# A change to a kernel

A Trainium2 kernel in raw Bass for eight cores. Each change is traced through the code before it is run; then its result is given, and at the end why.

## The inputs

From the reference program:

~~~python
kernel_name = 'mk_perceiver_d2_seqx_r2_b8dc39'
~~~

The reference program's inputs, by name, type and shape, before any split over the cores:

~~~text
x: float32 [4, 128, 512]
ctx_1024: float32 [4, 2048, 512]
mask_1_bf0: bool [1]
L0_xattn_W1: float32 [512, 512]
L0_xattn_b1: float32 [512]
L0_xattn_W2: float32 [512, 512]
L0_xattn_b2: float32 [512]
L0_xattn_W3: float32 [512, 512]
L0_attn_beta: float32 [16]
L0_attn_Wq: float32 [512, 512]
L0_attn_bq: float32 [512]
L0_attn_Wk: float32 [512, 512]
L0_attn_bk: float32 [512]
L0_attn_Wv: float32 [512, 512]
L0_attn_bv: float32 [512]
L0_attn_Wo: float32 [512, 512]
L0_attn_bo: float32 [512]
L0_ffn_Wg: float32 [8, 512]
L0_ffn_W1: float32 [8, 1024, 512]
L0_ffn_W2: float32 [8, 1024, 512]
L0_ffn_W3: float32 [8, 512, 1024]
L1_xattn_Wq: float32 [512, 512]
L1_xattn_Wk: float32 [512, 512]
L1_xattn_Wv: float32 [512, 512]
L1_xattn_Wo: float32 [512, 512]
L1_attn_W_qkv: float32 [3072, 512]
L1_attn_b_qkv: float32 [3072]
L1_attn_W_o: float32 [512, 1024]
L1_attn_b_o: float32 [512]
L1_ffn_w1: float32 [2048, 512]
L1_ffn_b1: float32 [2048]
L1_ffn_w2: float32 [512, 2048]
L1_ffn_b2: float32 [512]
~~~

## The kernel

This version passes the check below. Parts that the changes do not touch are left out, as marked.

~~~python
from contextlib import ExitStack
import concourse.bass as bass
from concourse import mybir
from concourse.alu_op_type import AluOpType as ALU
ACT = mybir.ActivationFunctionType
AX = mybir.AxisListType.X
F32 = mybir.dt.float32
F32R = mybir.dt.float32r
BF16 = mybir.dt.bfloat16
NCORES = 8
P = 128
D = 512
KC = D // P
NB = 4
OWN = NB - 1
SK = 2048
CH = 512
NCH = SK // CH
HC = CH // 2
NHC = SK // HC
# ... lines 21 to 35 left out
def build(nc, a, out, stages=LAST):
    ctx = ExitStack()
    with ctx:
        def sb(name, shape, dt=F32):
            return ctx.enter_context(nc.sbuf_tensor(name, shape, dt))
        def sem(name):
            return ctx.enter_context(nc.semaphore(name))
# ... lines 43 to 45 left out
        Y = sb("Y", [P, NB, D])
# ... lines 47 to 52 left out
        ident = sb("ident", [P, P])
        identb = sb("identb", [P, P], BF16)
        caus = sb("caus", [P, P])
        ones = sb("ones", [P, P])
# ... lines 57 to 62 left out
        bcol = sb("bcol", [P, 32])
        seen = sb("seen", [P, NB])
        side = sb("side", [P, 2])
        PS = ctx.enter_context(nc.psum_tensor("PS", [P, 8 * 512], F32))
        def bank(i, n=1):
            return PS[:, 512 * i:512 * (i + n)]
        def ar(kb, n):
            return AR[:, kb * KB:(kb + n) * KB]
        def tl(kb, n):
            return TL[:, kb * KB:(kb + n) * KB]
        def v3(ap, n):
            return ap.rearrange("p (a n) -> p a n", a=n)
        def rr(kb, n):
            return RR[:, kb * KB:(kb + n) * KB]
        def arr(kb, n):
            return ARR[:, (kb - 40) * KB:(kb - 40 + n) * KB]
        b1c, b2c = bcol[:, 0:4], bcol[:, 4:8]
        bqc, bkc = bcol[:, 8:16], bcol[:, 16:24]
        XT = v3(tl(0, 8), KC)
        BI = tl(8, 8)
        x_own, y_own = X[:, OWN, :], Y[:, OWN, :]
        own = slice(OWN, OWN + 1)
        a_ct = [ar(k, 8).rearrange("p (h k n) -> p h k n", h=2, k=KC) for k in (0, 8, 16, 96)]
        NRAW, NSPL, NFH = 3, 4, 6
        a_cn = [v3(x, 4) for x in (ar(24, 8), ar(32, 8), tl(0, 8))]
        a_nh = [v3(arr(k, 4), 2) for k in (48, 64, 104, 112)]
        a_nl = [v3(arr(k + 4, 4), 2) for k in (48, 64, 104, 112)]
        a_wa, a_wb = v3(ar(56, 8), KC), v3(ar(64, 8), KC)
        a_p = ar(72, 8)
# ... lines 92 to 105 stand in the diff
        a_ch = [v3(rr(16 + 8 * i, 4), KC) for i in range(NHR)]
        a_cl = [v3(rr(20 + 8 * i, 4), KC) for i in range(NHR)]
        a_qb = sb("a_qb", [P, NB])
        a_mx = sb("a_mx", [P, 2 * NB])
        a_m = sb("a_m", [P, NB])
        a_bias = sb("a_bias", [P, NB])
        a_rs = sb("a_rs", [P, 2 * NB])
        a_ri = sb("a_ri", [P, 2 * NB])
        b_w = [v3(ar(k, 8), KC) for k in (0, 8, 16, 96)]
        b_zf, b_s1, b_s2, b_s3 = ar(48, 10), ar(58, 10), ar(68, 10), ar(78, 10)
        b_z = v3(b_zf, NB + 1)
        b_pr = v3(b_s1[:, D:(NB + 1) * D], NB)
        b_beta = sb("b_beta", [P, 2 * H0])
# ... lines 119 to 217 left out
        x_landed = [sem(f"x_landed{i}") for i in range(2)]
# ... lines 219 to 222 left out
        ln_done = sem("ln_done")
        ln_turned = sem("ln_turned")
# ... lines 225 to 229 left out
        aw_landed = [sem(f"a_w{i}_landed") for i in range(2)]
        ab_landed = sem("a_b_landed")
        act_landed = [sem(f"a_ct{i}_landed") for i in range(4)]
        acn_landed = [sem(f"a_cn{i}_landed") for i in range(NRAW)]
        a_nhd = sem("a_cn_hi_done")
        a_nld = sem("a_cn_lo_done")
# ... lines 236 to 247 stand in the diff
        a_s = sem("a_s")
        a_nb = sem("a_nb")
# ... lines 250 to 345 left out
        block = ctx.enter_context(nc.Block())
        @block.sync
# ... lines 348 to 357 stand in the diff
                    sp.wait_ge(a_cld, 2 * (n - NCH + 1))
                sp.dma_start(a_ct[c], a["ctx_t"][n]).then_inc(act_landed[c], 16)
            def a_load_n(b, c):
                m = NCH * b + c
                if m >= NRAW:
                    ob, oc = divmod(m - NRAW, NCH)
                    if oc < NCH - 1:
                        sp.wait_ge(a_nld, NFH * ob + 2 * oc + 2)
# ... lines 366 to 372 stand in the diff
                a_load_n(0, c)
            for c in range(NCH):
                a_load_t(1, c)
            for b in range(NB):
# ... lines 377 to 381 left out
                a_load_n(b, 3)
                if b + 1 < NB:
# ... lines 384 to 390 stand in the diff
                    sp.dma_start(b_beta[:, 0:H0], a["beta"].partition_broadcast(P)).then_inc(bb_landed, 16)
                    sp.dma_start(seen[:, :], a["seen"]).then_inc(bb_landed, 16)
                    sp.dma_start(side[:, :], a["side"]).then_inc(bb_landed, 16)
                    sp.dma_start(c_wg[:, :, :], a["wgt"]).then_inc(cg_landed, 16)
            if stages >= 2:
                sp.wait_ge(a_cld, NHC * NB)
# ... lines 397 to 425 left out
            if stages >= 4:
# ... lines 427 to 433 left out
                sp.wait_ge(d_cld, NHC)
# ... lines 435 to 460 left out
        def _(pool):
            pool.memset(ident[:, :], 0.0).then_inc(const_step, 1)
            pool.memset(caus[:, :], 0.0).then_inc(const_step, 1)
            pool.memset(ones[:, :], 1.0).then_inc(const_ready, 1)
# ... lines 465 to 472 left out
            pool.tensor_copy(identb[:, :], ident[:, :]).then_inc(const_ready, 1)
# ... lines 474 to 493 left out
        def _(pe):
            def turn(n, ts):
                for t in ts:
                    pe.wait_ge(ln_done, NB * n + t + 1)
                    for c in range(KC):
                        last = pe.transpose(bank(c)[:, P * t:P * (t + 1)], Y[:, t, P * c:P * (c + 1)], ident[:, :])
                last.then_inc(ln_turned, 1)
            def turn_own(n, b):
                pe.wait_ge(ln_done, 2 * NB + n + 1)
                for c in range(KC):
                    last = pe.transpose(bank(b)[:, P * c:P * (c + 1)], y_own[:, P * c:P * (c + 1)], ident[:, :])
                last.then_inc(ln_turned, 1)
            def keep_clock(i, n):
                for _ in range(n):
                    pe.matmul(bank(i)[:, 0:P], ident[:, :], ident[:, :], start=True, stop=True)
            def gemm(dst, lhs, rhs, k):
                for i in range(k):
                    last = pe.matmul(dst, lhs(i), rhs(i), start=(i == 0), stop=(i == k - 1))
                return last
            def three(dst, k, lh, ll, rh, rl, split=None):
                for i in range(k):
                    if split is not None:
                        pe.wait_ge(a_lod, split + i + 1)
                    pe.matmul(dst, lh(i), rh(i), start=(i == 0), stop=False)
                    pe.matmul(dst, lh(i), rl(i), start=False, stop=False)
                    last = pe.matmul(dst, ll(i), rh(i), start=False, stop=(i == k - 1))
# ... lines 520 to 551 stand in the diff
                        three(bank(c)[:, HC * h:HC * (h + 1)], KC, lambda i: a_qh[:, i, tk], lambda i: a_ql[:, i, tk],
                              lambda i: a_ch[n % NHR][:, i, :], lambda i: a_cl[n % NHR][:, i, :]).then_inc(a_s, 1)
            def a_turn(b):
                for g in range(4):
# ... lines 556 to 558 left out
                    elif b and g == 0:
                        pe.wait_ge(a_phd, 4 * b)
                    elif b:
                        pe.wait_ge(a_pld, 3 * (b - 1) + g + 1)
                    for j in range(4):
                        last = pe.transpose(bank(ATB[g])[:, P * j:P * (j + 1)],
# ... lines 565 to 571 stand in the diff
                    pe.wait_ge(a_pld, 3 * b + j // 2 + 1)
                    pe.wait_ge(a_nld, NFH * b + j + 1)
# ... lines 574 to 581 left out
                pe.wait_ge(acn_landed[m % NRAW], 16 * (m // NRAW + 1))
                for i in range(4):
# ... lines 584 to 589 stand in the diff
                a_mix(b - 1)
                a_turn(b)
            def a_turn_out(ts):
                pe.wait_ge(a_o, ts[-1] + 1)
                for c in range(KC):
                    for t in ts:
                        last = pe.transpose(bank(c)[:, P * t:P * (t + 1)], a_ao[:, t, P * c:P * (c + 1)], ident[:, :])
                last.then_inc(o_turned, 1)
            def a_project(t, split=None):
                tk = slice(P * t, P * (t + 1))
                three(bank(AOB[t]), KC, lambda i: a_oh[:, i, tk], lambda i: a_ol[:, i, tk], lambda i: a_vh[:, i, :],
# ... lines 601 to 607 stand in the diff
            a_project(2)
            a_project(OWN, A_O + KC)
            if stages >= 2:
                turn(1, (0, 1))
            if stages >= 2:
                pe.wait_ge(xt_act, 1)
                for n, (m, t) in enumerate(B_ORDER):
                    if n == 2:
                        turn(1, (2, 3))
# ... lines 617 to 620 left out
                    gemm(bank(b_bank(m, t)), lambda i: XT[:, i, P * t:P * (t + 1)], lambda i: b_w[m][:, i, :], KC) \
# ... lines 622 to 635 left out
                gemm(bank(1), lambda i: XO[:, i, :], lambda i: b_w[3][:, i, :], KC).then_inc(proj_done, 1)
            if stages >= 3:
# ... lines 638 to 641 left out
                gemm(bank(6)[:, 0:NE], lambda i: XO[:, i, :], lambda i: c_wg[:, i, :], KC).then_inc(c_gate, 1)
# ... lines 643 to 679 left out
            if stages >= 4:
                c_out(NU - 2)
                def d_scores(i):
# ... lines 683 to 688 left out
                    for j in range(4):
                        rows = slice(DH0 * j, DH0 * (j + 1))
# ... lines 691 to 698 left out
                for n in range(NUN):
# ... lines 700 to 732 left out
                    if n == D_TOT and stages >= 5:
                        pe.wait_ge(d_uev, 8)
                        pe.wait_ge(q_abs, 2 * NA)
                        pe.matmul(bank(7)[:, 0:2 * NA], ones[:, :], q_sum[:, :], start=True, stop=True).then_inc(q_tot, 1)
# ... lines 737 to 742 left out
                def d_turned_scores(s):
# ... lines 744 to 759 left out
                    for k in range(4):
                        for j in range(4):
                            rows, keys = slice(DH0 * j, DH0 * (j + 1)), slice(CH * c + P * k, CH * c + P * (k + 1))
# ... lines 763 to 808 left out
            if stages >= 5:
# ... lines 810 to 822 left out
                for g in range(4):
                    for j in range(4):
                        h = e_head(g, j)
                        rows = slice(DH1 * (h % 2), DH1 * (h % 2) + DH1)
# ... lines 827 to 831 left out
                for f in range(2):
                    half = slice(D * f, D * (f + 1))
                    three(bank(5 + f), KC, lambda i: c_xh[:, i, :], lambda i: c_xl[:, i, :],
                          lambda i: e_vh[:, i, half], lambda i: e_vl[:, i, half]).then_inc(e_pj, 1)
# ... lines 836 to 875 left out
        def _(act):
            def copy(dst, src):
                return act.activation(dst, src, ACT.Copy)
            roots = [0]
            def take_root(t=own):
# ... lines 881 to 908 stand in the diff
                if n >= NHR:
                    act.wait_ge(a_s, n - NHR + 1)
                copy(a_ch[n % NHR], a_ct[c][:, n % 2, :, :]).then_inc(a_chd, 1)
# ... lines 912 to 914 left out
            def a_high_rows(n):
                m = NCH * (n // NFH) + n % NFH // 2
                act.wait_ge(acn_landed[m % NRAW], 16 * (m // NRAW + 1))
                if n >= NSPL:
# ... lines 919 to 935 stand in the diff
                    a_high(NHC * b + 5)
                    a_high_rows(NFH * (b - 1) + 0)
                    a_high(NHC * b + 6)
                    a_high_rows(NFH * (b - 1) + 1)
                    a_high(NHC * b + 7)
                    for j in range(2, NFH):
                        a_high_rows(NFH * (b - 1) + j)
                if b + 1 < NB:
# ... lines 944 to 950 stand in the diff
                if b:
                    act.wait_ge(a_t, 4 * b)
# ... lines 953 to 958 stand in the diff
                for g in range(4):
                    act.wait_ge(a_t, 4 * b + g + 1)
                    copy(a_ph[:, 4 * g:4 * g + 4, :] if g < 3 else a_pt, v3(bank(ATB[g]), 4)).then_inc(a_phd, 1)
            def a_high_out(n, ts):
                cols = slice(P * ts[0], P * (ts[-1] + 1))
                act.wait_ge(o_turned, n)
                for c in range(KC):
                    copy(a_oh[:, c, cols], bank(c)[:, cols]).then_inc(a_hid, 1)
# ... lines 967 to 973 left out
            if stages >= 2:
                take_root(slice(0, 2))
# ... lines 976 to 982 stand in the diff
                    cols = b_part(m)
                    act.wait_ge(b_zs, m + 1)
                    act.activation(b_s1[:, cols], b_zf[:, cols], ACT.Abs).then_inc(b_u, 1)
                    act.wait_ge(b_u, 2 * m + 1)
                    act.activation(b_s1[:, cols], b_s1[:, cols], ACT.Exp, scale=-1.0).then_inc(b_u, 1)
                    act.wait_ge(b_u, 2 * m + 2)
                    act.activation(b_s2[:, cols], b_s1[:, cols], ACT.Copy, bias=1.0).then_inc(b_w1p, 1)
                def b_log(m):
                    cols = b_part(m)
                    act.wait_ge(b_w1p, m + 1)
                    act.activation(b_s3[:, cols], b_s2[:, cols], ACT.Ln).then_inc(b_ln, 1)
# ... lines 994 to 996 left out
            if stages >= 3:
                def c_high(u):
# ... lines 999 to 1001 left out
                    copy(c_wh[u % NWS], c_w12[u % N12]).then_inc(c_hid, 1)
                def c_high_down(u):
# ... lines 1004 to 1006 left out
                    copy(c_3h[u % 2], c_w3[u % N3]).then_inc(c_3hd, 1)
                def c_high_gated(u):
# ... lines 1009 to 1011 left out
                    copy(c_gh[u % 2], v3(bank(2 + u % 2)[:, 0:HU], 2)).then_inc(c_ghd, 1)
                def d_high_weights(i):
                    act.wait_ge(w_landed[1 + i], W_D)
                    act.wait_ge(c_h, NU - 1 + i)
                    copy(d_wh[i], d_w[i]).then_inc(d_whd, 1)
                def d_high(n):
# ... lines 1018 to 1021 left out
                    copy(d_ch[n % 2], d_ct[c % 3][:, n % 2, :, :]).then_inc(d_chd, 1)
# ... lines 1023 to 1026 left out
                copy(c_xh, XO[:, :, :]).then_inc(c_xhd, 1)
# ... lines 1028 to 1048 left out
            if stages >= 4:
# ... lines 1050 to 1053 left out
                def d_shift(g):
                    act.wait_ge(d_mt, g + 1)
                    copy(d_mr[:, g, :], bank(7)[:, P * g:P * (g + 1)]).then_inc(d_mrd, 1)
                for n in range(NUN):
# ... lines 1058 to 1060 left out
                    if m:
                        copy(d_v[:, 2 * h + j, :], b).then_inc(d_uev, 1)
                    else:
                        copy(d_kt[:, 2 * j:2 * j + 2, HC * h:HC * (h + 1)], v3(b, 2)).then_inc(d_uev, 1)
# ... lines 1065 to 1069 left out
                    if n == NUN - 3:
                        copy(d_one, ones[:, :]).then_inc(d_oned, 1)
                    if n >= NUN - 2:
                        d_shift(n - NUN + 2)
                def d_weights(s):
# ... lines 1075 to 1078 left out
                    for half in range(2):
                        if half and s % NCH == 0 and s:
                            g = s // NCH - 1
                            act.wait_ge(d_mixed, 16 * (g + 1))
                            copy(d_xo[:, g, :], bank(6)[:, P * g:P * (g + 1)]).then_inc(d_ocd, 1)
                        act.activation(d_pt[s % NPT][:, 2 * half:2 * half + 2, :, :].rearrange("p j k n -> p (j k n)"),
                                       bank(d_pair(2 * s + half), 2), ACT.Exp, scale=float(DH0) ** -0.5).then_inc(d_exp, 1)
# ... lines 1086 to 1089 left out
            if stages >= 5:
                take_root()
                act.wait_ge(xo_done, 4)
                copy(c_xh, XO[:, :, :]).then_inc(c_xhd, 1)
                act.wait_ge(w_landed[2], W_E)
                for i in range(KC):
                    copy(e_vh[:, i, :], e_w[2][:, i, :]).then_inc(d_whd, 1)
# ... lines 1097 to 1101 left out
                copy(e_zt[:, 0:4, :], v3(bank(2), 4)).then_inc(e_zev, 1)
            if stages >= 6:
# ... lines 1104 to 1115 left out
                def f_take(f):
                    act.wait_ge(f_t, f + 1)
                    copy(f_ht[:, 4 * f:4 * f + 4, :], v3(bank(f).bitcast(BF16)[:, 0:D], 4)).then_inc(f_htd, 1)
# ... lines 1119 to 1124 left out
        def _(v):
# ... lines 1126 to 1143 left out
            def statistics(t):
                link(v.bn_stats(st[:, t, :], X[:, t, :]))
                link(v.bn_aggr(mv[:, t, :], st[:, t, :]))
            def layernorm(ts, rms=None):
                t = slice(ts[0], ts[-1] + 1)
                if rms is None:
                    root_of = v.tensor_scalar(rstd[:, t], mv[:, t, 1], 1e-5, 0.25, ALU.add, ALU.mult)
                else:
                    root_of = v.tensor_scalar(rstd[:, t], mv[:, t, 1], 0.25 * (1.0 + rms), 0.25 * rms * 1e-5,
                                              ALU.mult, ALU.add)
                inverse_root(root_of, t)
                for t in ts:
                    v.tensor_scalar(Y[:, t, :], X[:, t, :], mv[:, t, 0:1], rstd[:, t:t + 1],
                                    ALU.subtract, ALU.mult).then_inc(ln_done, 1)
            def take_own(turned, n, b):
                v.wait_ge(turned, n)
                v.tensor_copy(XO[:, :, :], v3(bank(b), KC)).then_inc(xo_done, 1)
            def add_own(n, b):
                v.wait_ge(proj_done, n)
                v.tensor_tensor(x_own, x_own, bank(b), ALU.add).then_inc(x_added, 1)
# ... lines 1164 to 1207 stand in the diff
                v.wait_ge(a_nhd, n + 1)
                v.tensor_tensor(a_nl[n % NSPL], a_cn[m % NRAW][:, 2 * (n % 2):2 * (n % 2) + 2, :],
                                a_nh[n % NSPL].bitcast(F32), ALU.subtract).then_inc(a_nld, 1)
            def a_take(b):
                link(v.tensor_tensor(a_ri[:, NB + b:NB + b + 1], a_rs[:, 2 * b:2 * b + 1],
                                     a_rs[:, 2 * b + 1:2 * b + 2], ALU.add))
                link(v.reciprocal(a_ri[:, b:b + 1], a_ri[:, NB + b:NB + b + 1]))
                v.wait_ge(a_pv, A_MIX * (b + 1))
                v.tensor_scalar(a_ao[:, b, :], bank(4), a_ri[:, b:b + 1], None, ALU.mult).then_inc(a_o, 1)
            def a_low_turned(b, g):
                ph = a_ph[:, 4 * g:4 * g + 4, :]
                v.wait_ge(a_phd, 4 * b + g + 1)
                v.tensor_tensor(a_pl[:, 4 * g:4 * g + 4, :], v3(bank(ATB[g]), 4), ph.bitcast(F32), ALU.subtract) \
                    .then_inc(a_pld, 1)
            for b in range(NB):
                if b:
                    a_low(NHC * b + 4)
                    a_low(NHC * b + 5)
                    a_low_rows(NFH * (b - 1) + 0)
                    a_low(NHC * b + 6)
                    a_low(NHC * b + 7)
                    for j in range(1, NSPL if b == OWN else NFH):
                        a_low_rows(NFH * (b - 1) + j)
                for f in range(2):
# ... lines 1232 to 1237 stand in the diff
                                ALU.subtract, ALU.mult).then_inc(a_nb, 1)
# ... lines 1239 to 1248 stand in the diff
                    a_take(OWN - 1)
                a_low_turned(b, 0)
                a_low_turned(b, 1)
                if b + 1 < NB:
                    a_low(NHC * (b + 1) + 2)
                a_low_turned(b, 2)
                if b + 1 < NB:
                    a_low(NHC * (b + 1) + 3)
# ... lines 1257 to 1259 left out
            def a_low_out(n, ts):
                cols = slice(P * ts[0], P * (ts[-1] + 1))
                for c in range(KC):
                    v.wait_ge(a_hid, A_O + n + c + 1)
                    v.tensor_tensor(a_ol[:, c, cols], bank(c)[:, cols], a_oh[:, c, cols].bitcast(F32), ALU.subtract) \
                        .then_inc(a_lod, 1)
            def a_add(t):
                v.wait_ge(proj_done, t + 1)
                v.tensor_tensor(X[:, t, :], X[:, t, :], bank(AOB[t]), ALU.add).then_inc(x_added, 1)
# ... lines 1269 to 1288 left out
            if stages >= 2:
                v.wait_ge(ln_done, 2 * NB)
                link(v.tensor_tensor(x_own, x_own, BI[:, 3 * D:4 * D], ALU.add))
                def b_add(i):
                    m, t = B_ORDER[i]
                    v.wait_ge(b_p, i + 1)
                    v.tensor_tensor(b_z[:, i, :], bank(b_bank(m, t)), BI[:, D * m:D * (m + 1)], ALU.add).then_inc(b_zq, 1)
                def b_scale(i, n):
# ... lines 1297 to 1299 left out
                    v.tensor_tensor(z4, z4, sc, ALU.mult).then_inc(b_zs, 1)
# ... lines 1301 to 1340 left out
                for t in range(NB):
                    v.wait_ge(b_p, NB + 1 + t + 1)
                    v.tensor_tensor(b_pr[:, t, :].rearrange("p (h d) -> p h d", h=H0),
                                    att[:, t, :].unsqueeze(2).broadcast_to([P, H0, DH0]),
                                    bank(b_bank(2, t)).rearrange("p (h d) -> p h d", h=H0), ALU.mult).then_inc(b_o, 1)
                def c_low(u):
                    v.wait_ge(c_hid, u + 1)
                    v.tensor_tensor(c_wl[u % NWS], c_w12[u % N12], c_wh[u % NWS].bitcast(F32), ALU.subtract) \
                        .then_inc(c_lod, 1)
                def c_low_down(u):
                    v.wait_ge(c_3hd, u + 1)
                    v.tensor_tensor(c_3l[u % 2], c_w3[u % N3], c_3h[u % 2].bitcast(F32), ALU.subtract).then_inc(c_3ld, 1)
                def c_low_gated(u):
                    v.wait_ge(c_ghd, u + 1)
                    v.tensor_tensor(c_gl[u % 2], v3(bank(2 + u % 2)[:, 0:HU], 2), c_gh[u % 2].bitcast(F32),
                                    ALU.subtract).then_inc(c_gtd, 1)
# ... lines 1357 to 1360 left out
                if stages >= 3:
                    c_low(1)
# ... lines 1363 to 1369 stand in the diff
                v.wait_ge(const_ready, N_CONST)
                gt, oh, g2, wt = c_k[:, 0, :], [c_k[:, 1, :], c_k[:, 2, :]], c_k[:, 3, :], c_k[:, 4, :]
                top = [c_s[:, 0:1], c_s[:, 1:2]]
                at = c_s[:, 2:3]
                link(v.tensor_copy(gt, bank(6)[:, 0:NE]))
                src = gt
                for i in range(2):
                    link(v.tensor_reduce(top[i], src, AX, ALU.max))
                    link(v.tensor_scalar(oh[i], src, top[i], None, ALU.is_equal))
                    link(v.tensor_tensor(oh[i], oh[i], rev8[:, :], ALU.mult))
                    link(v.tensor_reduce(at, oh[i], AX, ALU.max))
                    link(v.tensor_scalar(oh[i], oh[i], at, None, ALU.is_equal))
                    if i == 0:
                        link(v.scalar_tensor_tensor(g2, oh[0], NEG, gt, ALU.mult, ALU.add))
                        src = g2
                v.tensor_tensor(c_s[:, 3:4], top[1], top[0], ALU.subtract).then_inc(c_diff, 1)
# ... lines 1386 to 1390 left out
                def d_low_weights(i):
                    v.wait_ge(d_whd, i + 1)
                    v.tensor_tensor(d_wl[i], d_w[i], d_wh[i].bitcast(F32), ALU.subtract).then_inc(d_wld, 1)
                def d_low(n):
# ... lines 1395 to 1397 left out
                    v.tensor_tensor(d_cl[n % 2], d_ct[n // 2 % 3][:, n % 2, :, :], d_ch[n % 2].bitcast(F32),
                                    ALU.subtract).then_inc(d_cld, 1)
                for u in range(NU):
# ... lines 1401 to 1403 left out
                    v.tensor_tensor(c_g, c_sg, bank(u % 2)[:, HU:2 * HU], ALU.mult).then_inc(c_gd, 1)
# ... lines 1405 to 1424 left out
            if stages >= 4:
                statistics(OWN)
                layernorm([OWN])
                def q_means():
                    v.wait_ge(q_tot, 1)
                    link(v.tensor_reduce(wmean[:, :], bank(7)[:, 0:2 * NA].rearrange("p (i k) -> p i k", i=2), AX, ALU.add))
                    v.tensor_scalar(wmean[:, :], wmean[:, :], 1.0 / (D * FF), 1e-5, ALU.mult, ALU.max).then_inc(q_mean, 1)
# ... lines 1432 to 1434 left out
                def q_ternary(k):
# ... lines 1436 to 1440 left out
                    v.scalar_tensor_tensor(t, w, q_cut[:, 2 + i:3 + i], t, ALU.is_ge, ALU.add).then_inc(q_done, 1)
                def d_most(i):
# ... lines 1443 to 1450 left out
                    if c == NCH - 1:
                        heads = slice(4 * g, 4 * g + 4)
# ... lines 1453 to 1455 left out
                        v.wait_ge(d_nmd, g + 1)
                        v.tensor_copy(d_nx[:, g, :].rearrange("p (j n) -> p j n", j=4),
# ... lines 1458 to 1464 stand in the diff
                    if n in D_S:
                        d_most(D_S[n])
                    if n % 4 == 3 and n // 4 + 2 < NHC:
# ... lines 1468 to 1473 left out
                def d_partial(s):
# ... lines 1475 to 1478 left out
                    half = d_half[s % 2]
# ... lines 1480 to 1482 left out
                    v.tensor_tensor(d_ps[s % 2], half[:, :, 0, :], half[:, :, 1, :], ALU.add).then_inc(d_psd, 1)
                def d_divide(g):
                    cols = slice(P * g, P * (g + 1))
                    v.wait_ge(d_sumd, 16 * (g + 1))
                    v.reciprocal(d_inv[:, cols], bank(7)[:, cols]).then_inc(d_invd, 1)
# ... lines 1488 to 1492 left out
                    v.tensor_tensor(d_xo[:, g, :], d_xo[:, g, :] if g < KC - 1 else bank(6)[:, cols], d_inv[:, cols],
                                    ALU.mult).then_inc(d_o, 1)
# ... lines 1495 to 1500 left out
                d_divide(KC - 1)
# ... lines 1502 to 1508 stand in the diff
                    v.wait_ge(d_whd, 2 + i + 1)
                    v.tensor_tensor(e_vl[:, i, :], e_w[2][:, i, :], e_vh[:, i, :].bitcast(F32), ALU.subtract) \
                        .then_inc(d_wld, 1)
                v.wait_ge(eb_landed, 32)
                for m, (dst, bias, done) in enumerate(((e_qt, bqc, e_qd), (e_kt, bkc, e_kd))):
                    for f in range(2):
                        v.wait_ge(e_pj, 2 * m + f + 1)
                        v.tensor_tensor(dst[:, 4 * f:4 * f + 4, :], v3(bank(2 * m + f), 4),
                                        bias[:, 4 * f:4 * f + 4].unsqueeze(2).broadcast_to([P, 4, P]),
                                        ALU.add).then_inc(done, 1)
# ... lines 1519 to 1521 left out
                for g in range(4):
                    v.wait_ge(e_s, g + 1)
                    eg = e_e[:, 4 * g:4 * g + 4, :]
                    v.tensor_tensor(eg, v3(bank(SB[g]), 4), caus[:, :].unsqueeze(1).broadcast_to([P, 4, P]),
                                    ALU.add).then_inc(e_m, 1)
                    v.wait_ge(e_m, g + 1)
                    v.tensor_reduce(e_nm[:, 4 * g:4 * g + 4], eg, AX, ALU.max, negate=True).then_inc(e_mx, 1)
                for f in range(2):
                    half = slice(D * f, D * (f + 1))
# ... lines 1531 to 1536 left out
                    v.tensor_tensor(v4, v4, ri.unsqueeze(3).broadcast_to([P, 4, 2, DH1]), ALU.mult).then_inc(e_vs, 1)
                v.wait_ge(ln_done, 2 * NB + 3)
# ... lines 1539 to 1543 left out
            if stages >= 6:
                layernorm([OWN], rms=1e-5)
                v.wait_ge(ln_done, 2 * NB + 4)
# ... lines 1547 to 1555 left out
                v.tensor_scalar(f_yb, y_own, MAGIC, None, ALU.subtract).then_inc(f_ybd, 1)
# ... lines 1557 to 1567 left out
                for f in range(4):
                    part = slice(512 * f, 512 * (f + 1))
                    v.wait_ge(f_m1, f + 1)
                    v.scalar_tensor_tensor(f_h[:, part], bank(f), f_s[:, 5:6], f_b1[:, part],
                                           ALU.mult, ALU.add).then_inc(f_hd, 1)
# ... lines 1573 to 1581 left out
                v.tensor_scalar(f_s[:, 13:14], f_s[:, 11:12], 127.0, rstd[:, own], ALU.mult, ALU.mult).then_inc(f_scd, 1)
# ... lines 1583 to 1595 left out
                v.scalar_tensor_tensor(f_x, bank(4)[:, 0:DH], f_s[:, 12:13], f_x, ALU.mult, ALU.add).then_inc(x_added, 1)
def kernel(**inputs):
# ... lines 1598 to 1601 left out
    def rows(w):
        return w.reshape(-1, P, w.shape[1]).transpose(1, 0, 2)
    def columns(v):
        return v.reshape(-1, P).T
    qkv = a["L1_attn_W_qkv"].reshape(DQ, 3, D)
    bqkv = a["L1_attn_b_qkv"].reshape(DQ, 3)
    def up(name):
# ... lines 1609 to 1615 stand in the diff
        "l0a_w": np.stack([rows(a[f"L0_attn_W{n}"].T) for n in "qkvo"]),
        "l0a_bq": a["L0_attn_bq"], "l0a_bk": a["L0_attn_bk"], "l0a_bv": a["L0_attn_bv"], "l0a_bo": a["L0_attn_bo"],
        "wgt": rows(a["L0_ffn_Wg"].T),
        "moe_w12": np.concatenate([up("L0_ffn_W1"), up("L0_ffn_W2")], axis=3), "moe_w3": down,
        "l1x_w": np.stack([rows(a[f"L1_xattn_W{n}"].T) for n in "qkvo"]),
        "l1a_w": np.stack([rows(qkv[:, i].T) for i in range(3)]),
        "l1a_bv": bqkv[:, 2], "l1a_bo": a["L1_attn_b_o"], "l1a_wo": rows(a["L1_attn_W_o"].T),
        "w1t_f": rows(a["L1_ffn_w1"].T), "w2t_f": rows(a["L1_ffn_w2"].T),
# ... lines 1624 to 1649 left out
~~~

## The check

Each version is built for the chip and then run in the instruction-level simulator with its race detector on. The run must end, and the outputs must be finite and agree with the reference within bounds. A version can fail by a data race, a semaphore race, a deadlock, NaN or inf, wrong values, a read of memory that it has not written, or a refusal by the build. The simulator fills memory that was never written with NaN and refuses most reads of bytes that still belong to an earlier tile.

## Change 1, to the kernel above

~~~diff
--- before.py
+++ after.py
@@ -92,14 +92,13 @@
         a_ph, a_pl, a_pt = v3(arr(80, 6), 12), v3(arr(40, 6), 12), v3(ar(86, 2), 4)
         ATB = (5, 6, 7, 5)
         AOB = (5, 6, 7, 4)
-        a_qt, a_ao = v3(ar(88, 8), KC), v3(ar(88, 8), NB)
-        a_xh, a_xl = v3(rr(0, 8), KC), v3(rr(8, 8), KC)
-        a_qh, a_ql = a_xh, a_xl
-        a_th, a_tl = v3(rr(32, 8), KC), v3(rr(40, 8), KC)
-        a_wh = [[v3(rr(16 + 8 * m + 4 * i, 2), KC) for i in range(2)] for m in range(2)]
-        a_wl = [[v3(rr(18 + 8 * m + 4 * i, 2), KC) for i in range(2)] for m in range(2)]
-        def a_place(m, oc):
-            return 1 + oc + 2 * m + 2 * (oc >= 2)
+        a_ao = v3(ar(88, 8), NB)
+        a_w1h, a_w1l, a_w2h, a_w2l = [v3(rr(8 * i, 8), KC) for i in range(4)]
+        a_mh, a_ml = v3(arr(80, 8), KC), v3(arr(88, 8), KC)
+        a_xh, a_xl = v3(arr(104, 8), KC), v3(arr(112, 8), KC)
+        a_qh, a_ql = v3(rr(0, 8), KC), v3(rr(8, 8), KC)
+        a_prod = sb("a_prod", [P, KC])
+        a_w2b, a_w1b, a_bb = [sb(n, [P, w]) for n, w in (("a_w2b", KC), ("a_w1b", KC), ("a_bb", 1))]
         a_vh, a_vl = v3(rr(16, 8), KC), v3(rr(24, 8), KC)
         a_oh, a_ol = v3(rr(32, 8), KC), v3(rr(40, 8), KC)
         NHR = 4
@@ -236,12 +235,15 @@
         a_q = sem("a_q")
         a_whd = sem("a_wh_done")
         a_wld = sem("a_wl_done")
-        a_qev = sem("a_qev")
+        a_qev = sem("a_bias_products_taken")
         a_hid = sem("a_hi_done")
         a_lod = sem("a_lo_done")
-        A_X, A_T, A_Q, A_O = 0, KC, 2 * KC, 3 * KC
+        A_X = (KC, 2 * KC + 2)
+        A_Q = (KC + 2, 2 * KC + 4)
+        A_O = 3 * KC + 4
+        A_SPLIT = 4
         a_qpd = sem("a_qpd")
-        a_qbd = sem("a_qb_done")
+        a_qbd = sem("a_bias_products_done")
         a_qbe = sem("a_qb_taken")
         a_chd = sem("a_ch_done")
         a_cld = sem("a_cl_done")
@@ -348,10 +350,12 @@
         def _(sp):
             for i in range(2):
                 two = slice(2 * i, 2 * i + 2)
+                sp.dma_start(a_wa[:, two, :], a["w1n"][:, two, :]).then_inc(aw_landed[i], 16)
+                sp.dma_start(a_wb[:, two, :], a["w2n"][:, two, :]).then_inc(aw_landed[i], 16)
+            sp.dma_start(bcol[:, :], a["bcols"]).then_inc(ab_landed, 16)
+            for i in range(2):
+                two = slice(2 * i, 2 * i + 2)
                 sp.dma_start(X[:, two, :], a["x"][two].rearrange("b p d -> p b d")).then_inc(x_landed[i], 16)
-            sp.dma_start(a_wa, a["w1t"]).then_inc(aw_landed[0], 16)
-            sp.dma_start(bcol[:, :], a["bcols"]).then_inc(ab_landed, 16)
-            sp.dma_start(a_wb, a["w2n"]).then_inc(aw_landed[1], 16)
             def a_load_t(b, c):
                 n = NCH * b + c
                 if b:
@@ -366,7 +370,7 @@
                     else:
                         sp.wait_ge(a_pv, A_MIX * (ob + 1))
                 sp.dma_start(a_cn[m % NRAW], a["ctx_n"][m]).then_inc(acn_landed[m % NRAW], 16)
-            sp.wait_ge(aw_landed[1], 16)
+            sp.wait_ge(x_landed[0], 16)
             for c in range(NCH):
                 a_load_t(0, c)
             for c in range(NCH - 1):
@@ -384,7 +388,8 @@
                     a_load_n(b + 1, 0)
                     a_load_n(b + 1, 1)
                 if b == 1:
-                    sp.wait_ge(a_wld, a_place(0, KC - 1))
+                    sp.wait_ge(a_wld, A_SPLIT)
+                    sp.wait_ge(a_qbd, 2)
                     sp.dma_start(a_wa, a["w3t"]).then_inc(aw_landed[0], 16)
                     for i, name in enumerate(("l0a_bq", "l0a_bk", "l0a_bv", "l0a_bo")):
                         sp.dma_start(BI[:, D * i:D * (i + 1)], a[name].partition_broadcast(P)).then_inc(bb_landed, 16)
@@ -520,32 +525,64 @@
                 return last
             pe.wait_ge(const_ready, N_CONST)
             keep_clock(7, 20)
-            turn(0, (0, 1))
-            keep_clock(7, 10)
-            pe.wait_ge(ln_done, NB)
-            for c in range(KC):
-                for t in range(2, NB):
-                    last = pe.transpose(bank(c)[:, P * t:P * (t + 1)], Y[:, t, P * c:P * (c + 1)], ident[:, :])
-                last.then_inc(ln_turned, 1)
-            for oc in range(KC):
-                pe.wait_ge(a_wld, a_place(0, oc))
-                three(bank(4 + oc), KC, lambda i: a_wh[0][oc % 2][:, i, :], lambda i: a_wl[0][oc % 2][:, i, :],
-                      lambda i: a_xh[:, i, :], lambda i: a_xl[:, i, :], A_X if oc == 0 else None).then_inc(a_q, 1)
-            for oc in range(KC):
-                pe.wait_ge(a_wld, a_place(1, oc))
-                three(bank(oc), KC, lambda i: a_wh[1][oc % 2][:, i, :], lambda i: a_wl[1][oc % 2][:, i, :],
-                      lambda i: a_th[:, i, :], lambda i: a_tl[:, i, :], A_T if oc == 0 else None).then_inc(a_qpd, 1)
+            def a_product(half):
+                pe.wait_ge(a_wld, 2 * half + 2)
+                for xb in range(KC):
+                    rows = slice(P * xb, P * (xb + 1))
+                    for i in (2 * half, 2 * half + 1):
+                        pe.matmul(bank(4 + xb), a_w1h[:, i, rows], a_w2h[:, i, :], start=(i == 0), stop=False)
+                        pe.matmul(bank(4 + xb), a_w1h[:, i, rows], a_w2l[:, i, :], start=False, stop=False)
+                        last = pe.matmul(bank(4 + xb), a_w1l[:, i, rows], a_w2h[:, i, :], start=False,
+                                         stop=(i == KC - 1))
+                    if half:
+                        last.then_inc(a_q, 1)
+            def a_bias(b, w, col):
+                for c in range(KC):
+                    last = gemm(bank(b)[:, c:c + 1], lambda i: w[:, i, P * c:P * (c + 1)], lambda i: col[:, i:i + 1], KC)
+                return last
+            def a_turn_x(half):
+                pe.wait_ge(ln_done, 2 * half + 2)
+                for p in range(2):
+                    for c in (2 * p, 2 * p + 1):
+                        for t in range(2):
+                            at = 2 * P * (c % 2) + P * t
+                            last = pe.transpose(bank(2 * half + p)[:, at:at + P],
+                                                Y[:, 2 * half + t, P * c:P * (c + 1)], ident[:, :])
+                    last.then_inc(ln_turned, 1)
+            def q_at(half, cb):
+                return bank(4 + cb)[:, 0:2 * P] if half == 0 else bank(6 + cb // 2)[:, 2 * P * (cb % 2):2 * P * (cb % 2 + 1)]
+            def a_queries(half):
+                tk = slice(2 * P * half, 2 * P * (half + 1))
+                pe.wait_ge(a_lod, A_X[half] + 2)
+                for cb in range(KC):
+                    cols = slice(P * cb, P * (cb + 1))
+                    three(q_at(half, cb), KC, lambda i: a_mh[:, i, cols], lambda i: a_ml[:, i, cols],
+                          lambda i: a_xh[:, i, tk], lambda i: a_xl[:, i, tk]).then_inc(a_qpd, 1)
+            def a_query_bias(t):
+                for i in range(KC):
+                    for k, x in enumerate((a_xh, a_xl)):
+                        last = pe.matmul(bank(4)[:, t:t + 1], x[:, i, P * t:P * (t + 1)].bitcast(F32), a_w1b[:, i:i + 1],
+                                         start=(i == 0 and k == 0), stop=(i == KC - 1 and k == 1))
+                return last
+            a_product(0)
             pe.wait_ge(ab_landed, 16)
-            for t in range(NB):
-                last = gemm(bank(4)[:, t:t + 1], lambda i: a_qt[:, i, P * t:P * (t + 1)],
-                            lambda i: b2c[:, i:i + 1], KC)
-            last.then_inc(a_qbd, 1)
-            pe.wait_ge(a_lod, A_Q + KC)
+            a_bias(2, a_wb, b1c).then_inc(a_qbd, 1)
+            a_product(1)
+            a_turn_x(0)
+            a_bias(3, a_wa, b2c)
+            pe.wait_ge(a_qev, 1)
+            gemm(bank(3)[:, KC:KC + 1], lambda i: ones[:, :], lambda i: a_prod[:, i:i + 1], KC).then_inc(a_qbd, 1)
+            a_queries(0)
+            pe.wait_ge(a_qev, 3)
+            a_turn_x(1)
+            pe.wait_ge(a_lod, A_Q[0] + KC)
             def a_scores(b):
                 tk = slice(P * b, P * (b + 1))
                 for c in range(NCH):
                     if b:
                         pe.wait_ge(a_exp, 2 * (b - 1) + 1 + c // 2)
+                    elif c == 2:
+                        pe.wait_ge(a_lod, A_X[1] + 2)
                     for h in range(2):
                         n = NHC * b + 2 * c + h
                         pe.wait_ge(a_cld, n + 1)
@@ -565,7 +602,7 @@
                                             a_p[:, CH * g + P * j:CH * g + P * (j + 1)], ident[:, :])
                     last.then_inc(a_t, 1)
             def a_mix(b):
-                pe.wait_ge(a_qbe, 1)
+                pe.wait_ge(a_qbe, 2)
                 if b:
                     pe.wait_ge(a_o, b)
                 for j in range(NFH):
@@ -584,6 +621,13 @@
                     last = pe.matmul(bank(4), a_pt[:, i, :], a_cn[m % NRAW][:, i, :], start=False, stop=(i == 3))
                 last.then_inc(a_pv, 1)
             a_scores(0)
+            a_query_bias(0).then_inc(a_qbd, 1)
+            a_queries(1)
+            pe.wait_ge(a_qbe, 1)
+            for t in range(1, NB):
+                last = a_query_bias(t)
+            last.then_inc(a_qbd, 1)
+            pe.wait_ge(a_lod, A_Q[1] + KC)
             a_turn(0)
             for b in range(1, NB):
                 a_scores(b)
@@ -601,7 +645,7 @@
                       lambda i: a_vl[:, i, :], split).then_inc(proj_done, 1)
             a_turn_out(range(OWN))
             a_mix(OWN)
-            pe.wait_ge(a_wld, 2 * KC + 1)
+            pe.wait_ge(a_wld, A_SPLIT + 1)
             a_project(0, A_O)
             a_project(1)
             a_turn_out([OWN])
@@ -881,28 +925,33 @@
                 roots[0] += 1
                 act.wait_ge(root_asked, roots[0])
                 act.activation(root[:, t], rstd[:, t], ACT.Sqrt).then_inc(root_done, 1)
+            for half in range(2):
+                two = slice(2 * half, 2 * half + 2)
+                act.wait_ge(aw_landed[half], 32)
+                copy(a_w1h[:, two, :], a_wa[:, two, :]).then_inc(a_whd, 1)
+                copy(a_w2h[:, two, :], a_wb[:, two, :]).then_inc(a_whd, 1)
             take_root(slice(0, 2))
+            for xb in range(KC):
+                act.wait_ge(a_q, xb + 1)
+                copy(a_mh[:, xb, :], bank(4 + xb)).then_inc(a_hid, 1)
+            def a_high_x(half):
+                tk = slice(2 * P * half, 2 * P * (half + 1))
+                for p in range(2):
+                    act.wait_ge(ln_turned, 2 * half + p + 1)
+                    copy(a_xh[:, 2 * p:2 * p + 2, tk], v3(bank(2 * half + p), 2)).then_inc(a_hid, 1)
+            def a_high_queries(half):
+                tk = slice(2 * P * half, 2 * P * (half + 1))
+                act.wait_ge(a_qev, 2)
+                for cb in range(KC):
+                    if half == 0:
+                        act.wait_ge(a_qpd, cb + 1)
+                        src = bank(4 + cb)[:, 0:2 * P]
+                    else:
+                        act.wait_ge(a_qpd, KC + 2 * (cb // 2) + 2)
+                        src = bank(6 + cb // 2)[:, 2 * P * (cb % 2):2 * P * (cb % 2 + 1)]
+                    act.activation(a_qh[:, cb, tk], src, ACT.Identity, bias=a_w2b[:, cb:cb + 1]).then_inc(a_hid, 1)
+            a_high_x(0)
             take_root(slice(2, NB))
-            def a_high_weights(m, oc):
-                act.wait_ge(aw_landed[m], 16)
-                if oc >= 2:
-                    act.wait_ge(a_qpd if m else a_q, oc - 1)
-                copy(a_wh[m][oc % 2], (a_wa, a_wb)[m][:, :, P * oc:P * (oc + 1)]).then_inc(a_whd, 1)
-            a_high_weights(0, 0)
-            a_high_weights(0, 1)
-            for c in range(KC):
-                act.wait_ge(ln_turned, c + 2)
-                copy(a_xh[:, c, :], bank(c)).then_inc(a_hid, 1)
-            a_high_weights(1, 0)
-            a_high_weights(1, 1)
-            act.wait_ge(ab_landed, 16)
-            for oc in range(KC):
-                act.wait_ge(a_q, oc + 1)
-                act.activation(a_qt[:, oc, :], bank(4 + oc), ACT.Identity, bias=b1c[:, oc:oc + 1]).then_inc(a_qev, 1)
-                act.wait_ge(a_qev, oc + 1)
-                copy(a_th[:, oc, :], a_qt[:, oc, :]).then_inc(a_hid, 1)
-                if oc < 2:
-                    a_high_weights(0, oc + 2)
             def a_high(n):
                 c = n // 2 % NCH
                 act.wait_ge(act_landed[c], 16 * (n // NHC + 1))
@@ -919,17 +968,11 @@
                     act.wait_ge(a_pv, a_eaten(n - NSPL))
                 copy(a_nh[n % NSPL], a_cn[m % NRAW][:, 2 * (n % 2):2 * (n % 2) + 2, :]).then_inc(a_nhd, 1)
             a_high(0)
-            for oc in range(KC):
-                act.wait_ge(a_qpd, oc + 1)
-                copy(a_qh[:, oc, :], bank(oc)).then_inc(a_hid, 1)
-                if oc < 2:
-                    a_high_weights(1, oc + 2)
+            a_high_queries(0)
             a_high(1)
-            for n in range(2, NHR):
+            a_high_x(1)
+            for n in range(2, NHC):
                 a_high(n)
-            for n in range(NHR, NHC):
-                a_high(n)
-            act.wait_ge(a_wld, 2 * KC)
             for b in range(NB):
                 if b:
                     a_high(NHC * b + 4)
@@ -944,7 +987,7 @@
                     for n in range(NHR):
                         a_high(NHC * (b + 1) + n)
                 if b == OWN:
-                    act.wait_ge(aw_landed[0], 32)
+                    act.wait_ge(aw_landed[0], 48)
                     act.wait_ge(a_s, NHC * NB)
                     copy(a_vh, a_wa).then_inc(a_whd, 1)
                 act.wait_ge(a_nb, b + 1)
@@ -953,6 +996,10 @@
                 for f in range(2):
                     act.activation(a_p[:, 1024 * f:1024 * (f + 1)], bank(2 * f, 2), ACT.Exp, bias=a_bias[:, b:b + 1],
                                    scale=1.0 / 32, accum_out=a_rs[:, 2 * b + f:2 * b + f + 1]).then_inc(a_exp, 1)
+                if b == 0:
+                    a_high_queries(1)
+                    act.wait_ge(a_wld, A_SPLIT)
+                    act.wait_ge(a_qbd, 4)
                 if b == OWN:
                     for j in range(NSPL):
                         a_high_rows(NFH * OWN + j)
@@ -976,7 +1023,7 @@
                 for i in range(2):
                     if i:
                         take_root(slice(2, 4))
-                    act.wait_ge(ln_turned, KC + 2 + i)
+                    act.wait_ge(ln_turned, KC + 1 + i)
                     half = slice(2 * P * i, 2 * P * (i + 1))
                     copy(XT[:, :, half], v3(bank(0, 4), KC)[:, :, half]).then_inc(xt_act, 1)
                 def b_exp(m):
@@ -1164,44 +1211,53 @@
                 v.wait_ge(x_added, n)
                 statistics(OWN)
             everything = list(range(NB))
-            for i in range(2):
-                v.wait_ge(x_landed[i], 16)
-                statistics(2 * i)
-                statistics(2 * i + 1)
-                layernorm(everything[2 * i:2 * i + 2])
-            def a_low_weights(m, oc):
-                v.wait_ge(a_whd, a_place(m, oc))
-                v.tensor_tensor(a_wl[m][oc % 2], (a_wa, a_wb)[m][:, :, P * oc:P * (oc + 1)],
-                                a_wh[m][oc % 2].bitcast(F32), ALU.subtract).then_inc(a_wld, 1)
-            a_low_weights(0, 0)
-            for c in range(KC):
-                v.wait_ge(a_hid, A_X + c + 1)
-                v.tensor_tensor(a_xl[:, c, :], bank(c), a_xh[:, c, :].bitcast(F32), ALU.subtract).then_inc(a_lod, 1)
-            a_low_weights(0, 1)
-            a_low_weights(1, 0)
-            a_low_weights(1, 1)
-            for oc in range(KC):
-                v.wait_ge(a_hid, A_T + oc + 1)
-                v.tensor_tensor(a_tl[:, oc, :], a_qt[:, oc, :], a_th[:, oc, :].bitcast(F32), ALU.subtract) \
-                    .then_inc(a_lod, 1)
-                if oc < 2:
-                    a_low_weights(0, oc + 2)
+            for half in range(2):
+                two = slice(2 * half, 2 * half + 2)
+                for m, (raw, hi, lo) in enumerate(((a_wa, a_w1h, a_w1l), (a_wb, a_w2h, a_w2l))):
+                    v.wait_ge(a_whd, 2 * half + m + 1)
+                    v.tensor_tensor(lo[:, two, :], raw[:, two, :], hi[:, two, :].bitcast(F32), ALU.subtract) \
+                        .then_inc(a_wld, 1)
+            v.wait_ge(ab_landed, 16)
+            v.tensor_tensor(a_prod[:, :], b1c, b2c, ALU.mult).then_inc(a_qev, 1)
+            def a_normal(half):
+                v.wait_ge(x_landed[half], 16)
+                statistics(2 * half)
+                statistics(2 * half + 1)
+                layernorm(everything[2 * half:2 * half + 2])
+            def a_low_x(half):
+                tk = slice(2 * P * half, 2 * P * (half + 1))
+                for p in range(2):
+                    v.wait_ge(a_hid, A_X[half] + p + 1)
+                    v.tensor_tensor(a_xl[:, 2 * p:2 * p + 2, tk], v3(bank(2 * half + p), 2),
+                                    a_xh[:, 2 * p:2 * p + 2, tk].bitcast(F32), ALU.subtract).then_inc(a_lod, 1)
+            def a_low_queries(half):
+                tk = slice(2 * P * half, 2 * P * (half + 1))
+                for cb in range(KC):
+                    src = bank(4 + cb)[:, 0:2 * P] if half == 0 else \
+                        bank(6 + cb // 2)[:, 2 * P * (cb % 2):2 * P * (cb % 2 + 1)]
+                    v.wait_ge(a_hid, A_Q[half] + cb + 1)
+                    v.scalar_tensor_tensor(a_ql[:, cb, tk], src, a_w2b[:, cb:cb + 1], a_qh[:, cb, tk].bitcast(F32),
+                                           ALU.add, ALU.subtract).then_inc(a_lod, 1)
+            a_normal(0)
+            v.wait_ge(a_qbd, 1)
+            v.tensor_copy(a_w2b[:, :], bank(2)[:, 0:KC]).then_inc(a_qev, 1)
+            for xb in range(KC):
+                v.wait_ge(a_hid, xb + 1)
+                v.tensor_tensor(a_ml[:, xb, :], bank(4 + xb), a_mh[:, xb, :].bitcast(F32), ALU.subtract).then_inc(a_lod, 1)
+            a_low_x(0)
+            v.wait_ge(a_qbd, 2)
+            v.tensor_copy(a_bb[:, :], bank(3)[:, KC:KC + 1])
+            v.tensor_copy(a_w1b[:, :], bank(3)[:, 0:KC]).then_inc(a_qev, 1)
+            a_normal(1)
             def a_low(n):
                 v.wait_ge(a_chd, n + 1)
                 v.tensor_tensor(a_cl[n % NHR], a_ct[n // 2 % NCH][:, n % 2, :, :], a_ch[n % NHR].bitcast(F32),
                                 ALU.subtract).then_inc(a_cld, 1)
+            a_low_queries(0)
             a_low(0)
-            for oc in range(KC):
-                v.wait_ge(a_hid, A_Q + oc + 1)
-                v.tensor_tensor(a_ql[:, oc, :], bank(oc), a_qh[:, oc, :].bitcast(F32), ALU.subtract).then_inc(a_lod, 1)
-                if oc < 2:
-                    a_low_weights(1, oc + 2)
-            for n in range(1, NHR):
-                a_low(n)
-            v.wait_ge(a_qbd, 1)
-            v.tensor_copy(a_qb[:, :], bank(4)[:, 0:NB]).then_inc(a_qbe, 1)
-            v.wait_ge(a_qbe, 1)
-            for n in range(NHR, NHC):
+            a_low(1)
+            a_low_x(1)
+            for n in range(2, NHC):
                 a_low(n)
             def a_low_rows(n):
                 m = NCH * (n // NFH) + n % NFH // 2
@@ -1232,6 +1288,11 @@
                     v.wait_ge(a_s, NHC * b + 4 * f + 4)
                     last = v.tensor_reduce(a_mx[:, 2 * b + f:2 * b + f + 1], bank(2 * f, 2), AX, ALU.max)
                 link(last)
+                if b == 0:
+                    v.wait_ge(a_qbd, 3)
+                    v.wait_ge(a_qev, 3)
+                    v.tensor_tensor(a_qb[:, 0:1], bank(4)[:, 0:1], a_bb[:, :], ALU.add).then_inc(a_qbe, 1)
+                    v.wait_ge(a_qbe, 1)
                 link(v.tensor_scalar(a_m[:, b:b + 1], a_mx[:, 2 * b:2 * b + 1], a_mx[:, 2 * b + 1:2 * b + 2],
                                      a_qb[:, b:b + 1], ALU.max, ALU.add))
                 v.tensor_scalar(a_bias[:, b:b + 1], a_m[:, b:b + 1], a_qb[:, b:b + 1], -1.0 / 32,
@@ -1239,10 +1300,15 @@
                 if b + 1 < NB:
                     a_low(NHC * (b + 1))
                     a_low(NHC * (b + 1) + 1)
+                    if b == 0:
+                        a_low_queries(1)
+                        v.wait_ge(a_qbd, 4)
+                        v.tensor_scalar(a_qb[:, 1:NB], bank(4)[:, 1:NB], a_bb[:, :], None, ALU.add).then_inc(a_qbe, 1)
+                        v.wait_ge(a_qbe, 2)
                 else:
                     for j in range(NSPL, NFH):
                         a_low_rows(NFH * (b - 1) + j)
-                    v.wait_ge(a_whd, 2 * KC + 1)
+                    v.wait_ge(a_whd, A_SPLIT + 1)
                     v.tensor_tensor(a_vl, a_wa, a_vh.bitcast(F32), ALU.subtract).then_inc(a_wld, 1)
                     for j in range(NSPL):
                         a_low_rows(NFH * OWN + j)
@@ -1363,7 +1429,7 @@
                 add_own(X_B, 1)
             if stages >= 3:
                 layernorm([OWN])
-                take_own(ln_turned, KC + 4, 7)
+                take_own(ln_turned, KC + 3, 7)
                 v.wait_ge(c_xhd, 1)
                 v.tensor_tensor(c_xl, XO[:, :, :], c_xh.bitcast(F32), ALU.subtract).then_inc(c_xld, 1)
                 v.wait_ge(c_gate, 1)
@@ -1458,7 +1524,7 @@
                                       d_nm[:, heads].unsqueeze(2).broadcast_to([P, 4, DH0])).then_inc(d_nxd, 1)
                 for n in range(NUN):
                     if n == 7:
-                        take_own(ln_turned, KC + 5, 5)
+                        take_own(ln_turned, KC + 4, 5)
                     if n == D_Q:
                         v.wait_ge(d_q, 1)
                         v.tensor_copy(d_qt, bank(4)).then_inc(d_qtd, 1)
@@ -1502,7 +1568,7 @@
                 add_own(X_D, 2)
             if stages >= 5:
                 layernorm([OWN], rms=1.1920929e-07)
-                take_own(ln_turned, KC + 6, 4)
+                take_own(ln_turned, KC + 5, 4)
                 v.wait_ge(c_xhd, 2)
                 v.tensor_tensor(c_xl, XO[:, :, :], c_xh.bitcast(F32), ALU.subtract).then_inc(c_xld, 1)
                 def e_low_values(i):
@@ -1609,7 +1675,7 @@
         return a[name].reshape(NU, HU, KC, P).transpose(0, 3, 2, 1)
     down = a["L0_ffn_W3"].reshape(NE, D, UE, HU // P, P).transpose(0, 2, 4, 3, 1).reshape(NU, P, HU // P, D)
     shared = {
-        "w1t": rows(a["L0_xattn_W1"].T), "w2n": rows(a["L0_xattn_W2"]), "w3t": rows(a["L0_xattn_W3"].T),
+        "w1n": rows(a["L0_xattn_W1"]), "w2n": rows(a["L0_xattn_W2"]), "w3t": rows(a["L0_xattn_W3"].T),
         "bcols": np.concatenate([columns(a["L0_xattn_b1"]), columns(a["L0_xattn_b2"]), columns(bqkv[:, 0]),
                                  columns(bqkv[:, 1]), np.zeros((P, 8), np.float32)], axis=1),
         "beta": a["L0_attn_beta"],
~~~

### Trace

1. Hunks in order.
- Buffers: `a_w1h..a_w2l` take rr 0-32. `a_mh, a_ml` take arr 80-96 and `a_xh, a_xl` arr 104-120. `a_qh, a_ql` take rr 0-16. New small tiles are `a_prod`, `a_w2b`, `a_w1b`, `a_bb`.
- Constants: `A_X=(4,10)`, `A_Q=(6,12)`, `A_O=16`, `A_SPLIT=4`; `a_qev`, `a_qbd` get new meanings.
- SP: `a_wa`, `a_wb` arrive in halves, two DMAs per `aw_landed[i]`; then `bcol`, then X.
- SP: the context loads wait for `x_landed[0]`, and the `w3t` reload for `a_wld` 4 and `a_qbd` 2.
- PE: `a_product`, `a_bias`, `a_turn_x`, `a_queries`, `a_query_bias`; banks 0-7.
- PE: `a_mix` waits `a_qbe` 2, the projection `a_wld` 5.
- ACT: high parts of weights, product, x and queries; `aw_landed[0]` 48; later `ln_turned` counts.
- DVE: the low parts, bias copies, `a_qb` in two pieces, later `ln_turned` counts.
- Host: `w1t` becomes `w1n`.

2. Counters. `a_hid` from ACT: product 4, x half 0 6, queries half 0 10, x half 1 12, queries half 1 16. DVE's `a_lod` runs in the same order: 4, 6, 10, 12, 16. PE waits `A_X[0]+2`=6, `A_Q[0]+KC`=10, `A_X[1]+2`=12, `A_Q[1]+KC`=16. They agree, and `A_O`=16 starts the output split. `ln_turned`: `a_turn_x` gives 2 per half, so 4, one below the former 5. The shifted waits KC+1+i, KC+3, KC+4 and KC+5 match.

3. Weight halves. SP issues `sp.dma_start(a_wa[:, two, :], ...)` and `sp.dma_start(a_wb[:, two, :], ...)`, both on `aw_landed[i]`. ACT waits `aw_landed[half], 32`, the full sum of two DMAs, so neither can be missing. The `w3t` load raises `aw_landed[0]` to 48, as waited. DVE waits `a_whd` 1 to 4 and raises `a_wld` 1 to 4. `a_product(0)` waits `a_wld` 2 and reads only i=0,1; `a_product(1)` waits 4 and reads i=2,3. The products are ordered.

4. `a_bias(2, a_wb, b1c)` stands between the two products. Its gemm has k=KC: `lambda i: w[:, i, P*c:P*(c+1)]`. For c=0 it reads `a_wb[:, 0, 0:128]`, then i=1, 2, 3; a middle c=2 reads columns 256:384 of the same four rows; c=3 columns 384:512. Rows i=2,3 are written by the DMA of `two = slice(2, 4)`, which signals `aw_landed[1]`.
Does PE have any order after that DMA at this point? Its waits so far are `const_ready`, `a_wld >= 2`, and `ab_landed >= 16`. `a_wld` 2 comes from `a_whd` 2, which comes from `aw_landed[0]` 32: half 0 only. `ab_landed` belongs to the `bcol` DMA, issued on SP after the weight DMAs.

5. Could the later `bcol` completion stand for the earlier `a_wb` one? The Trainium skill's page on DMA says that completion is not FIFO per issuing engine, and that one queue is no substitute for waiting on the first DMA's own semaphore. The SP lines have no wait between the `a_wb` half-1 DMA and `bcol`. So nothing orders the DMA write of `a_wb[:, 2:4, :]` against the PE read. The wait that would have covered it, `pe.wait_ge(a_wld, 2*half+2)` with half=1, comes in `a_product(1)`, after the bias gemm. This is an unordered write and read of SBUF on every schedule.

6. The other bias, `a_bias(3, a_wa, b2c)`, follows `a_product(1)`, whose `a_wld` 4 includes `aw_landed[1]`; `b2c` is under `ab_landed`. It closes. The `a_prod` sum waits `a_qev` 1, and `ones` is under `const_ready`.

7. PSUM accumulation. In `a_bias`, columns of one bank are opened one after another, each with `start` at i=0. That clears bits and not data, so finished columns stay. The same holds for the two queries of banks 6 and 7 and for `a_query_bias` columns of bank 4. `a_product` keeps one group open per bank 4-7, with the bias in bank 2, so no `start` disturbs an open group.

8. Bank reuse. `a_queries(0)` overwrites banks 4-7 after `a_lod` 6, past DVE's product reads. `a_turn_x(1)` writes banks 2,3 after `a_qev` 3, past the bias copies. `a_scores(0)` takes banks 0,1 after `a_lod` 10 and banks 2,3 after 12. `a_queries(1)` takes banks 6,7 after `a_lod` 10. ACT waits `a_qpd` 6 and 8, both queries of a bank complete before it reads. `pe.wait_ge(a_qbe, 1)` separates DVE's read of bank 4 column 0 from columns 1-3.

9. SBUF reuse. `a_ch[0]` at rr 16-20 and `a_qh` at rr 0-8 overwrite the weight splits after ACT's `a_q` 4, past the product matmuls. `a_nh[2]` at 104 covers `a_xh`, and `a_nh[1]` at 64 covers `a_wb`; ACT waits `a_qbd` 4 and `a_wld` 4, DVE waits `a_qbd` 4. The `a_wa` reload waits `a_qbd` 2. `a_ph` over `a_mh` follows `a_t`, behind `a_queries(1)` on PE.

10. Progress. DVE's `a_normal(0)` asks its root, and ACT answers after the weight copies, which need only DMAs. DVE's `a_qbd` 1 and 2 need PE with `a_qev` 1, already raised. ACT's `a_high_x(1)` needs `ln_turned` 3, which needs `a_qev` 3 and `ln_done` 4; ACT's second root precedes it. `a_qbd` 3 follows `a_scores(0)`, and `a_qbe` 1 lets PE go on. `a_qbd` and `a_qev` each have one incrementing engine. No cycle shows.

11. Weighing: counts, banks and waits hold together except for the half-1 rows of `a_wb` in step 4. Values may still come out right where the DMAs happen to finish in order, but the race detector should see a DMA write and a PE read with no semaphore path between them. The forecast is a data race on `a_wb[:, 2:4, :]`; the residual chance of a pass is that the detector treats one queue's DMAs as ordered.

Verdict before the run: it fails with a data race (chance of passing: 17 in 100).

### Result

The version failed with a data race.

~~~text
PsumBankConflict: PSUM bank conflict (core 0): DVE READ(PS) and the earlier Activation READ(PS) both use PSUM bank 6, partitions 0-31, and nothing orders them: the earlier instruction is Activation instruction #34 and engine DVE is only synchronized with Activation instructions through #33.
Prior Instruction I-4228 : ACT Activation wait:S[a_qpd]>=6 out=[dt.float32r@RR_set+768:[[12288, 128], [1, 256]]] in=[dt.float32@PS_set+3328:[[4096, 128], [1, 256]], dt.float32@a_w2b_set+1:[[4, 128], [1, 1]], 1, 0] func=ActivationFunctionType.Identity  update:S[a_hi_done]++1
Current Instruction I-5226 : DVE TensorScalarPtr wait:S[a_hi_done]>=13 out=[dt.float32r@RR_set+2304:[[12288, 128], [1, 256]]] in=[dt.float32@PS_set+3072:[[4096, 128], [1, 256]], dt.float32@a_w2b_set:[[4, 128], [1, 1]], dt.float32@RR_set+256:[[12288, 128], [1, 256]]] op0=AluOpType.add reverse0=False op1=AluOpType.subtract reverse1=False apply_transpose=False is_tensor_scalar_addr=False is_scalar_tensor_tensor=True is_tensor_tensor_scan=False negate_second_output=False  update:S[a_lo_done]++1
~~~

## Trying a fix

PS offset 3328 in the prior instruction is 6*512+256, the cb=1 read of ACT's `a_high_queries(1)`, gated by `a_qpd` 6. Offset 3072 in the current one is bank 6 from column 0, DVE's cb=0 read in `a_low_queries(1)`, gated by `a_hid` 13. Half 1 packs two blocks per bank. ACT raises `a_hid` to 13 after cb=0 and goes on to cb=1 in the same bank, which count 13 does not cover, so two engines read bank 6 unordered. The change's `v.wait_ge(a_hid, A_Q[half] + cb + 1)` suits half 0 only, with one block per bank. DVE must wait for both ACT reads of a bank: 14 for bank 6, 16 for bank 7, where cb=2 has the same slip. A hold on ACT instead would need `a_lod` between its copies.

~~~diff
--- before.py
+++ after.py
@@ -1236,5 +1236,5 @@
                     src = bank(4 + cb)[:, 0:2 * P] if half == 0 else \
                         bank(6 + cb // 2)[:, 2 * P * (cb % 2):2 * P * (cb % 2 + 1)]
-                    v.wait_ge(a_hid, A_Q[half] + cb + 1)
+                    v.wait_ge(a_hid, A_Q[half] + (2 * (cb // 2) + 2 if half else cb + 1))
                     v.scalar_tensor_tensor(a_ql[:, cb, tk], src, a_w2b[:, cb:cb + 1], a_qh[:, cb, tk].bitcast(F32),
                                            ALU.add, ALU.subtract).then_inc(a_lod, 1)
~~~

Half 1 now waits 14, 14, 16, 16, and half 0 keeps 7 to 10. ACT reaches 16 without needing `a_lod` from this half, so no cycle arises, and PE rewrites banks 6 and 7 only after `a_lod` 16. No total changes. The race forecast on `a_wb` was not reported, though PE issues that read before the half-1 queries. The remaining risk is a later overlap or a left-out line that the early stop hid. Chance of passing: 82 in 100.

The patched version passed the check.

The run confirms that the waits 14, 14, 16, 16 clear the report, and that no later fault was hidden behind it in the check; the patched version was not run on a chip. The patch cures the fault and keeps the whole change. It gives up the overlap of DVE's first read of a bank with ACT's second. The same line mends bank 7, whose old wait of 15 no message had named.

## Why change 1 failed

The deciding rule, in the message and in the Trainium skill's page on PSUM, is that two engines may not access one bank and quadrant at once, reads included. That page measured ScalarE and VectorE reads together raising the error and mostly returning wrong data, so on a chip such an overlap can end in both. Before the change each query block had its own bank, `bank(oc)`, so a wait per block was enough.

The trace in hindsight. The outcome was reached by a wrong cause: the trace blamed `a_wb`, while the reported pair reads a PSUM bank.

Step 8 came nearest: it set ACT's waits of 6 and 8 beside the shared banks, but never DVE's wait beside ACT's next read.

Step 5, "nothing orders the DMA write", is false by the Trainium skill's page on DMA. The `bcol` load and the `a_wb` half both span 128 partitions, so k is 16 for each, and each engine's increment lands after that engine's earlier writes. The page's counterexample is a later DMA with k = 1. Step 4's own statements about the waits are true; only the conclusion that step 5 drew from them falls.

Step 11, "counts, banks and waits hold together except", is false: two of DVE's waits were one too low. Its "the race detector should see" is refuted: the patched version keeps that bias gemm where it stood and passed. The chip was not run.

To carry over. When a change packs two blocks into one PSUM bank, check that any two accesses by different engines to that bank and the same 32-partition quadrant are ordered by a wait on one side or the other, not only the accesses to the same block, and count two reads as a conflict.
